# A change to a kernel

A Trainium2 kernel in raw Bass. Each change is traced through the code before it is run; then its result is given, and at the end why.

## The inputs

The reference program's inputs, by name, type and shape:

~~~text
x: float32 [2, 2048, 512]
ctx_1024: float32 [2, 154, 512]
itok_BxS2_4_31999: int32 [2, 154]
ctxb_2048x64: float32 [2, 154, 64]
mask_BxS2_ik0: int32 [2, 154]
L0_xattn_A: float32 [64, 64]
L0_xattn_Bmat: float32 [512, 64]
L0_xattn_Cmat: float32 [64, 512]
L0_xattn_W_in: float32 [512, 512]
L0_xattn_b_in: float32 [512]
L0_xattn_W_qkv: float32 [1536, 512]
L0_xattn_b_qkv: float32 [1536]
L0_xattn_W_o: float32 [512, 512]
L0_xattn_b_o: float32 [512]
L0_xattn_W_prog: float32 [512, 64]
L0_xattn_b_prog: float32 [512]
L0_xattn_g1: float32 [512]
L0_xattn_beta1: float32 [512]
L0_xattn_g2: float32 [512]
L0_xattn_beta2: float32 [512]
L1_xattn_Wq: float32 [512, 1024]
L1_xattn_bq: float32 [1024]
L1_xattn_Wk: float32 [512, 1024]
L1_xattn_bk: float32 [1024]
L1_xattn_Wv: float32 [512, 1024]
L1_xattn_bv: float32 [1024]
L1_xattn_Wo: float32 [1024, 512]
L1_xattn_bo: float32 [512]
L1_xattn_gamma: float32 [512]
L1_xattn_beta: float32 [512]
~~~

## The kernel

This version passes the check below. Parts that the changes do not touch are left out, as marked.

~~~python
from collections import Counter
from contextlib import ExitStack
import concourse.bass as bass
from concourse import mybir
F32 = mybir.dt.float32
F32R = mybir.dt.float32r
I32 = mybir.dt.int32
ALU = mybir.AluOpType
ACT = mybir.ActivationFunctionType
AX_X = mybir.AxisListType.X
P = 128
D = 512
KC = D // P
BATCH, SEQ = 2, 2048
TOKENS = BATCH * SEQ
BLOCK = 512
TILES = BLOCK // P
NBLK = TOKENS // BLOCK
BLK_PER_BATCH = SEQ // BLOCK
SLOTS = 2 * TILES
KEYS = 154
MAIN = P
REM = KEYS - MAIN
GAP = 32
CW = 2 * MAIN + 2 * GAP
HD = 64
PAIRW = 2 * KEYS
SECOND = MAIN + GAP
PW = SECOND + KEYS
STATE = 64
EPS = 1e-5
SCALE = 1.0 / 8.0
MASKED = 3.0e38
NO_KEY = 2.0e38
CHUNK = 16
CHUNKS = SEQ // CHUNK
ROUNDS = 2
SETTLED = 2.0 ** -18
def load_row(row):
    return row.rearrange("(a n) -> a n", a=1).broadcast_to([P, row.shape[0]])
PREV, CUR, NEXT = -1, 0, 1
TURN, AHEAD, VALUES, LOW_X, LOW_CAT, FILL, DRAIN, REFILL, STORE = range(9)
def layer0_places():
    steps = TILES * KC
    put = [(g - 2, AHEAD, "S", g) for g in range(steps)] + [(g, TURN, "PT", g) for g in range(steps)]
    put += [(g + 1, VALUES, "PV", g) for g in range(steps)]
    for t in range(TILES):
        end = KC * (t + 1)
        put += [(end, DRAIN, "ON", t), (end + 1, REFILL, "OT", t), (end + 2, LOW_CAT, "OL", t), (end + 3, FILL, "WO", t),
                (end + 4, DRAIN, "RD", t), (end + 5, DRAIN, "RN", t), (end + 5, STORE, "ST", t),
                (end + 7, REFILL, "YT", t), (end + 8, LOW_CAT, "YL", t), (end + 9, FILL, "U", t)]
    for j, (load, norm, turn) in enumerate(((0, 0, 1), (0, 1, 3), (1, 5, 6), (5, 8, 9))):
        put += [(load - steps, STORE, "LD", j), (norm - steps, STORE, "LN", j)]
        put += [(turn - steps, FILL, "XT", j), (turn + 1 - steps, LOW_X, "XL", j)]
    put += [(g, FILL, "Q", c) for c, g in enumerate((10 - steps, 12 - steps, 14 - steps, 0))]
    return steps, put
def layer1_places():
    pairs = 2 * KC
    steps = TILES * pairs
    put = [(g - 2, AHEAD, "S", g) for g in range(steps)] + [(g, TURN, "PT", g) for g in range(steps)]
    put += [(g + 1, VALUES, "PV", g) for g in range(steps)]
    for o in range(2 * TILES):
        end = KC * (o + 1)
        put += [(end, DRAIN, "ON", o), (end + 1, REFILL, "OT", o), (end + 2, LOW_CAT, "OL", o), (end + 3, FILL, "WO", o)]
        if o % 2:
            put += [(end + 4, DRAIN, "RD", o // 2), (end + 5, DRAIN, "RN", o // 2), (end + 7, STORE, "ST", o // 2)]
    for j, (load, add, turn) in enumerate(((0, 4, 5), (0, 6, 7), (0, 8, 9), (7, 11, 12))):
        put += [(load - steps, STORE, "LD", j), (j - steps, TURN, "HS", j), (add - steps, FILL, "SS", j)]
        put += [(turn - steps, FILL, "XT", j), (turn + 1 - steps, LOW_X, "XL", j)]
    put += [(g, FILL, "Q", c) for c, g in enumerate((13 - steps, 17 - steps, 21 - steps, 25 - steps, 29 - steps, 0, 2, 4))]
    return steps, put
class Plan:
    def __init__(self, steps, put):
        self.steps, self.put = steps, sorted(put, key=lambda x: (x[0], x[1]))
    def start(self):
        return [(kind, NEXT, idx) for step, _, kind, idx in self.put if step < 0]
    def items(self, first=False, last=False):
        at = []
        for rel in (PREV, CUR, NEXT):
            if (rel == PREV and first) or (rel == NEXT and last):
                continue
            for step, phase, kind, idx in self.put:
                here = step + rel * self.steps
                if 0 <= here < self.steps:
                    at.append((here, phase, kind, rel, idx))
        return [(kind, rel, idx) for _, _, kind, rel, idx in sorted(at, key=lambda x: (x[0], x[1]))]
    def end(self):
        return [(kind, CUR, idx) for step, _, kind, idx in self.put if step >= self.steps]
ALSO = {"SS": ("T", "drained"), "XT": ("T",), "OT": ("T",), "YT": ("T",),
        "XL": ("split", "drained"), "OL": ("split", "drained"), "YL": ("split", "drained"),
        "Q": ("G",), "U": ("G", "cat_read"), "WO": ("cat_read",)}
def counted(items, par):
    n = Counter()
    for kind, rel, idx in items:
        n[kind] += 1
        n.update(ALSO.get(kind, ()))
        if kind in ("LD", "ST"):
            n[kind, TILES * ((par + rel) % 2) + idx] += 1
    return n
class Item:
    def __init__(self, kind, blk, par, idx, seen, per=None, trip=0):
        self.kind, self.blk, self.par, self.idx = kind, blk, par, idx
        self.seen, self.per, self.trip = Counter(seen), per or {}, trip
    def done(self, x):
        return self.seen[x] + (self.per[x] * self.trip if self.per.get(x) else 0)
    def side(self, x):
        assert self.per.get(x, 0) % 2 == 0
        return self.seen[x] % 2
    @property
    def batch(self):
        return self.blk // BLK_PER_BATCH
    @property
    def tile(self):
        return self.blk * TILES + self.idx
    @property
    def slot(self):
        return TILES * self.par + self.idx
def walk(eng, plan):
    base = Counter()
    def straight(some, n, par):
        for kind, rel, idx in some:
            yield Item(kind, n + rel, (par + rel) % 2, idx, base)
            base.update(counted([(kind, rel, idx)], par))
    yield from straight(plan.start(), -1, 1)
    yield from straight(plan.items(first=True), 0, 0)
    body = plan.items()
    trips = (NBLK - 2) // 2
    per = counted(body, 1) + counted(body, 0)
    with eng.Fori(0, trips, 1) as i:
        seen = Counter(base)
        for half in range(2):
            n, par = 2 * i + (1 + half), (1 + half) % 2
            for kind, rel, idx in body:
                yield Item(kind, n + rel, (par + rel) % 2, idx, seen, per, i)
                seen.update(counted([(kind, rel, idx)], par))
    for x in per:
        base[x] += per[x] * trips
    yield from straight(plan.items(last=True), NBLK - 1, (NBLK - 1) % 2)
    yield from straight(plan.end(), NBLK - 1, (NBLK - 1) % 2)
def after(eng, sem, value):
    if isinstance(value, int) and value <= 0:
        return
    eng.wait_ge(sem, value)
class Chain:
    def __init__(self, eng, sem):
        self.eng, self.sem, self.n = eng, sem, 0
    def then(self, ins):
        self.n += 1
        ins.then_inc(self.sem, 1)
        self.eng.wait_ge(self.sem, self.n)
def product(nc, out, stationary, moving, start, stop):
    (sh, sl), (mh, ml) = stationary, moving
    nc.tensor.matmul(out, sh, mh, start=start, stop=False)
    nc.tensor.matmul(out, sh, ml, start=False, stop=False)
    return nc.tensor.matmul(out, sl, mh, start=False, stop=stop)
def build(nc, a, y_dram):
    scratch = nc.dram_tensor("x1_dram", (TOKENS, D), F32, kind="Internal").ap()
    with ExitStack() as ctx:
        sb, sem = makers(nc, ctx)
        keep = dict(
            ident=sb("ident", [P, P], F32),
            hu=sb("hu", [P, BATCH, 1 + SEQ], F32),
            aa=sb("aa", [P, STATE], F32),
            cc=sb("cc", [P, D], F32),
            bank=[ctx.enter_context(nc.psum_tensor(f"bank{i}", [P, 512], F32)) for i in range(8)],
        )
        with ExitStack() as c0:
            sb0, _ = makers(nc, c0)
            l0 = attention_tensors(sb0, "0", KC)
            l0 |= dict(
                wu=[sb0(f"wu_{x}", [P, KC, P], F32R) for x in ("high", "low")],
                ubias=sb0("ubias", [P, 1], F32),
                mod=sb0("mod", [P, BATCH, D], F32),
            )
            with ExitStack() as cp:
                prepare_layer0(nc, cp, sem, a, keep, l0)
            with ExitStack() as cw:
                run_layer(nc, cw, sem, 0, keep, l0, a["x"], scratch)
        with ExitStack() as c1:
            sb1, _ = makers(nc, c1)
            l1 = attention_tensors(sb1, "1", 2 * KC)
            l1 |= dict(
                mask=sb1("mask", [P, BATCH, 2, KEYS], F32),
                gamma=sb1("gamma", [P, D], F32),
                beta=sb1("beta", [P, D], F32),
            )
            with ExitStack() as cs:
                scan_and_prepare_layer1(nc, cs, sem, a, keep, l1)
            with ExitStack() as cw:
                run_layer(nc, cw, sem, 1, keep, l1, scratch, y_dram)
def makers(nc, ctx):
    sb = lambda name, shape, dt: ctx.enter_context(nc.sbuf_tensor(name, shape, dt))
    sem = lambda name: ctx.enter_context(nc.semaphore(name))
    return sb, sem
def attention_tensors(sb, tag, pairs):
    width = pairs * P
    return dict(
        pairs=pairs,
        wq=[sb(f"wq{tag}_{x}", [P, KC, width], F32R) for x in ("high", "low")],
        wo=[sb(f"wo{tag}_{x}", [P, pairs, D], F32R) for x in ("high", "low")],
        nbq=sb(f"nbq{tag}", [P, pairs], F32),
        kbd=sb(f"kbd{tag}", [P, BATCH, pairs, PAIRW], F32),
        vm=sb(f"vm{tag}", [P, BATCH, width], F32),
        vr=sb(f"vr{tag}", [P, BATCH, pairs, P], F32),
        bo=sb(f"bo{tag}", [P, D], F32),
    )
def evacuate_keys(nc, bank, l, u, bias):
    for e, (main, rem) in enumerate(((0, MAIN), (KEYS + REM, KEYS))):
        rows = slice(HD * e, HD * e + HD)
        nc.scalar.activation(l["kbd"][rows, :, u, main:main + MAIN],
                             bank[rows, 0:2 * MAIN].rearrange("p (b k) -> p b k", b=BATCH),
                             ACT.Identity, bias=bias[rows])
        last = nc.scalar.activation(l["kbd"][rows, :, u, rem:rem + REM],
                                    bank[rows, 2 * MAIN:CW].rearrange("p (b k) -> p b k", b=BATCH)[:, :, 0:REM],
                                    ACT.Identity, bias=bias[rows])
    return last
def evacuate_values(nc, bank, l, group, col):
    if group < BATCH:
        return nc.scalar.activation(l["vm"][:, group, col:col + D], bank[:], ACT.Copy)
    first = col // P
    for b in range(BATCH):
        for e in range(2):
            src = bank[GAP * b:GAP * b + REM, :].rearrange("p (u e d) -> p u e d", e=2, d=HD)[:, :, e, :]
            last = nc.scalar.activation(l["vr"][GAP * e:GAP * e + REM, b, first:first + D // P,
                                                HD * e:HD * e + HD], src, ACT.Copy)
    return last
def context_columns(group):
    return slice(group * MAIN, group * MAIN + (MAIN if group < BATCH else 2 * GAP))
def context_transposes(nc, bank, src, group, ident):
    w = MAIN if group < BATCH else 2 * GAP
    for k in range(KC):
        last = nc.tensor.transpose(bank[:, w * k:w * k + w], src[0:w, group, P * k:P * k + P], ident[0:w, 0:w])
    return last
def split_weight(nc, dve, l_pair, src, done):
    high, low = l_pair
    nc.vector.tensor_copy(high, src).then_inc(done[0], 1)
    done[1] += 1
    dve.wait_ge(done[0], done[1])
    nc.vector.tensor_tensor(low, src, high.bitcast(F32), ALU.subtract).then_inc(done[0], 1)
    done[1] += 1
def prepare_layer0(nc, ctx, sem, a, keep, l0):
    sb, _ = makers(nc, ctx)
    bank, ident = keep["bank"], keep["ident"]
    NQKV = 3 * KC
    nat = sb("nat", [P, NQKV + KC, D], F32)
    g1, b1 = sb("g1_row", [P, D], F32), sb("beta1_row", [P, D], F32)
    wt = sb("wt", [P, 4, KC, D], F32)
    product_out = sb("product_out", [P, D], F32)
    vbo = sb("values_bias_through_wo", [P, D], F32)
    wb = sb("wb", [P, NQKV], F32)
    bqkv = sb("bqkv_col", [P, NQKV], F32)
    wbias = sb("wbias", [P, NQKV], F32)
    vb_wide = sb("vb_wide", [P, KC, P], F32)
    cx, cxn = sb("cx", [P, 3, D], F32), sb("cxn", [P, 3, D], F32)
    ct = sb("cnT", [P, KC, CW], F32)
    stats, mv = sb("ctx_stats", [P, 3, 6], F32), sb("ctx_mv", [P, 3, 2], F32)
    half, rstd = sb("ctx_minus_half", [P, 3], F32), sb("ctx_rstd", [P, 3], F32)
    win, bm = sb("win", [P, KC, D], F32), sb("bm", [P, KC, P], F32)
    wur, wug = sb("wu_raw", [P, KC, P], F32), sb("wu_scaled", [P, KC, P], F32)
    g2, b2, b_in = sb("g2_col", [P, KC], F32), sb("beta2_col", [P, KC], F32), sb("b_in_col", [P, KC], F32)
    a2 = sb("a2", [STATE, 2 * STATE], F32)
    pp, ppr = sb("pp", [P, BATCH, 64], F32), sb("pp_rem", [P, BATCH, 64], F32)
    wp, wpt = sb("wprog", [P, KC, 64], F32), sb("wprogT", [64, D], F32)
    bp = sb("bprog_row", [P, D], F32)
    ones = sb("ones", [P, P], F32)
    mean, mean_wide = sb("mean", [64, BATCH], F32), sb("mean_wide", [64, BATCH, P], F32)
    ctx_in, row_in, small_in, win_in = sem("p_ctx_in"), sem("p_row_in"), sem("p_small_in"), sem("p_win_in")
    w_in = [sem(f"p_w_in{i}") for i in range(4)]
    padded, zeroed, consts, pool_step = sem("p_padded"), sem("p_zeroed"), sem("p_consts"), sem("p_pool_step")
# ... lines 270 to 275 left out
    jobs += [("aa", 0), ("wprogT", 0), ("mean", 0), ("wu", 0), ("ubias", 0), ("mod", 0), ("mod", 1), ("bo", 0)]
    after_job = {job: n + 1 for n, job in enumerate(jobs)}
    rows_order = list(range(KC, NQKV)) + list(range(KC))
    after_row = {r: n + 1 for n, r in enumerate(rows_order)}
    SMALL = 16 * 14
    block = ctx.enter_context(nc.Block())
    @block.sync
    def _(sp):
        sp.wait_ge(padded, 1)
        for b in range(BATCH):
            sp.dma_start(cx[:, b, :], a["ctx"][b, 0:MAIN, :]).then_inc(ctx_in, 16)
            sp.dma_start(cx[GAP * b:GAP * b + REM, 2, :], a["ctx"][b, MAIN:KEYS, :]).then_inc(ctx_in, 16)
        sp.dma_start(g1[:], load_row(a["g1"])).then_inc(row_in, 16)
        sp.dma_start(b1[:], load_row(a["beta1"])).then_inc(row_in, 16)
        wqkv = a["W_qkv"].rearrange("(m r p) n -> m p r n", p=P, r=KC)
        for m in (1, 2, 0):
            sp.dma_start(nat[:, KC * m:KC * m + KC, :], wqkv[m]).then_inc(w_in[m], 16)
        sp.dma_start(nat[:, NQKV:, :], a["W_o"].rearrange("(r p) n -> p r n", p=P)).then_inc(w_in[3], 16)
    @block.scalar
    def _(act):
# ... lines 296 to 309 left out
        act.dma_start(win[:], a["W_in"].rearrange("(c p) n -> p c n", p=P)).then_inc(win_in, 16)
        for n, (kind, i) in enumerate(jobs):
            act.wait_ge(filled, n + 1)
            x = bank[n % 8]
# ... lines 314 to 367 left out
    def _(dve):
# ... lines 369 to 371 left out
        for g in range(3):
            w = MAIN if g < BATCH else 2 * GAP
            step.then(nc.vector.bn_stats(stats[0:w, g, :], cx[0:w, g, :]))
            step.then(nc.vector.bn_aggr(mv[0:w, g, :], stats[0:w, g, :]))
        nc.vector.tensor_scalar(mv[:, :, 1], mv[:, :, 1], EPS, None, ALU.add).then_inc(ctx_stats, 1)
        dve.wait_ge(row_in, 32)
        for r in rows_order:
            dve.wait_ge(w_in[r // KC], 16)
            step.then(nc.vector.tensor_tensor_reduce(out=product_out[:], in0=nat[:, r, :], in1=b1[:], scale=1.0,
                                                     scalar=0.0, op0=ALU.mult, op1=ALU.add,
                                                     accum_out=wb[:, r:r + 1]))
            nc.vector.tensor_tensor(nat[:, r, :], nat[:, r, :], g1[:], ALU.mult).then_inc(scaled, 1)
            if r == NQKV - 1:
                dve.wait_ge(small_in, SMALL)
                nc.vector.tensor_tensor(wbias[:, KC:], bqkv[:, KC:], wb[:, KC:], ALU.add).then_inc(biases, 1)
        step.then(nc.vector.tensor_tensor(wbias[:, 0:KC], bqkv[:, 0:KC], wb[:, 0:KC], ALU.add))
        nc.vector.tensor_scalar(l0["nbq"][:], wbias[:, 0:KC], -SCALE, None, ALU.mult)
        dve.wait_ge(consts, 2)
# ... lines 390 to 407 left out
        for b in range(BATCH):
            dve.wait_ge(drained, after_job["mod", b])
            nc.vector.tensor_tensor(l0["mod"][:, b, :], l0["mod"][:, b, :], bp[:], ALU.add)
        dve.wait_ge(drained, after_job["bo", 0])
        nc.vector.tensor_tensor(l0["bo"][:], l0["bo"][:], vbo[:], ALU.add)
    @block.tensor
    def _(pe):
        pe.wait_ge(consts, 2)
        for n, (kind, i) in enumerate(jobs):
            after(pe, drained, n - 7)
            x = bank[n % 8]
# ... lines 419 to 470 left out
def scan_and_prepare_layer1(nc, ctx, sem, a, keep, l1):
    sb, _ = makers(nc, ctx)
    bank, ident, hu, aa = keep["bank"], keep["ident"], keep["hu"], keep["aa"]
    U = l1["pairs"]
    W = U * P
# ... lines 476 to 491 left out
    jobs += [("values", (g, half)) for half in range(W // D) for g in range(3)] + [("bo", 0)]
    after_job = {job: n + 1 for n, job in enumerate(jobs)}
    SMALL = 16 * (4 + 7)
    SCAN_STEPS = ROUNDS * CHUNK
    before = hu[:, :, 0:SEQ].rearrange("p b (c s) -> p b c s", s=CHUNK)
# ... lines 497 to 519 left out
    def _(pool):
        nc.gpsimd.memset(cx[0:2 * GAP, 2, :], 0.0).then_inc(padded, 1)
        nc.gpsimd.memset(ones[:], 1.0).then_inc(consts, 1)
        nc.gpsimd.memset(l1["kbd"][:], 0.0).then_inc(zeroed, 1)
        nc.gpsimd.memset(l1["vr"][:], 0.0).then_inc(zeroed, 1)
    @block.tensor
    def _(pe):
        def scan_step(t, s):
            for b in range(BATCH):
                pe.wait_ge(h_ready, BATCH * s + b + 1)
                nc.tensor.matmul(bank[b][0:STATE, 0:CHUNKS], aa[:], before[:, b, :, bass.ds(t, 1)],
                                 start=True, stop=True).then_inc(z_ready, 1)
# ... lines 532 to 539 left out
        with pe.If(unsettled > 0):
            with pe.Fori(0, CHUNKS - ROUNDS, 1) as r:
                with pe.Fori(0, CHUNK, 1) as t:
                    scan_step(t, r * CHUNK + t + SCAN_STEPS)
        for n, (kind, i) in enumerate(jobs):
            after(pe, drained, n - 7)
            x = bank[n % 8]
# ... lines 547 to 572 left out
    def _(act):
        def scan_step(t, s):
            for b in range(BATCH):
                act.wait_ge(z_ready, BATCH * s + b + 1)
                nc.scalar.activation(state[0:STATE, b, :, bass.ds(t, 1)], bank[b][0:STATE, 0:CHUNKS].unsqueeze(2),
                                     ACT.Silu).then_inc(h_ready, 1)
# ... lines 579 to 587 left out
        with act.If(unsettled > 0):
            with act.Fori(0, CHUNKS - ROUNDS, 1) as r:
                with act.Fori(0, CHUNK, 1) as t:
                    scan_step(t, r * CHUNK + t + SCAN_STEPS)
        for n, (kind, i) in enumerate(jobs):
            act.wait_ge(filled, n + 1)
            x = bank[n % 8]
# ... lines 595 to 609 left out
    def _(dve):
# ... lines 611 to 619 left out
        step.then(nc.vector.tensor_scalar(l1["nbq"][:], l1["nbq"][:], -SCALE, None, ALU.mult))
        for h, (dst, src, n) in enumerate(((0, 0, KEYS), (REM, 0, MAIN), (0, MAIN, REM))):
            nc.vector.tensor_scalar(l1["mask"][:, :, min(h, 1), dst:dst + n], mask_in[:, :, src:src + n], 0, MASKED,
                                    ALU.is_equal, ALU.mult)
# ... lines 624 to 631 left out
        step.then(nc.vector.tensor_scalar(diff[:], diff[:], limit[:], None, ALU.is_le))
        nc.vector.tensor_reduce(good[:], diff[:].rearrange("p b c -> p (b c)"), AX_X, ALU.add).then_inc(goods_ready, 1)
        dve.wait_ge(goods_summed, 1)
        nc.vector.tensor_scalar(flag[:], bank[2][0:1, 0:1], float(STATE * BATCH * CHUNKS) - 0.5, None,
# ... lines 636 to 640 left out
        dve.wait_ge(drained, after_job["bo", 0])
        nc.vector.tensor_tensor(l1["bo"][:], l1["bo"][:], vbo[:], ALU.add)
def run_layer(nc, ctx, sem, layer, keep, l, src_dram, dst_dram):
    sb, _ = makers(nc, ctx)
    name = lambda x: f"{x}_l{layer}"
    U = l["pairs"]
# ... lines 647 to 667 left out
    S, PT, O, T, G, W = keep["bank"][0:2], keep["bank"][2], keep["bank"][3], keep["bank"][4:6], keep["bank"][6], keep["bank"][7]
# ... lines 669 to 685 left out
    def _(sp):
        for it in walk(sp, plan):
            if it.kind == "LD":
                if layer == 0:
                    after(sp, s["out_ready"], it.done("RN"))
                else:
                    after(sp, slot_out[it.slot], 16 * it.done(("ST", it.slot)))
                sp.dma_start(ring[:, it.slot, :], src_dram[rows(it), :]).then_inc(slot_in[it.slot], 16)
            elif it.kind == "ST":
                sp.wait_ge(s["out_ready"], it.done("ST") + 1)
                if layer == 0:
                    sp.dma_start(dst_dram[rows(it), :], out[:, it.idx % 2, :]).then_inc(slot_out[it.idx % 2], 16)
# ... lines 698 to 702 left out
    def _(pe):
        def transposes(it, chunk):
            after(pe, s["T_drained"], it.done("T") - 1)
            for k in range(KC):
                last = nc.tensor.transpose(T[it.side("T")][:, P * k:P * k + P], chunk(k), ident[:])
            last.then_inc(s[it.kind + "_filled"], 1)
        for it in walk(pe, plan):
            if it.kind == "SS":
                pe.wait_ge(s["hs_ready"], it.done("SS") + 1)
                after(pe, s["T_drained"], it.done("T") - 1)
                nc.tensor.matmul(T[it.side("T")][:], hs[:, it.idx, :], cc[:], start=True, stop=True).then_inc(
                    s["SS_filled"], 1)
            elif it.kind == "XT":
                if layer == 0:
                    pe.wait_ge(s["tile_normed"], it.done("XT") + 1)
                    transposes(it, lambda k: xn[:, it.idx % 2, P * k:P * k + P])
                else:
# ... lines 720 to 737 left out
            elif it.kind == "PT":
                pe.wait_ge(s["probs_ready"], it.done("PT") + 1)
                after(pe, s["pt_drained"], it.done("PT"))
                side = it.idx % 2
                for n, col in enumerate((0, SECOND + REM, MAIN)):
                    last = nc.tensor.transpose(PT[:, P * n:P * n + P], probs[:, side, col:col + P], ident[:])
                last.then_inc(s["pt_filled"], 1)
# ... lines 745 to 760 left out
            elif it.kind == "WO":
# ... lines 762 to 769 left out
                last.then_inc(s["cat_used"], 1)
            elif it.kind == "YT":
                pe.wait_ge(s["out_normed"], it.done("YT") + 1)
                transposes(it, lambda k: yn[:, P * k:P * k + P])
            elif it.kind == "U":
# ... lines 775 to 781 left out
    def _(act):
        bank_T = [t[:].rearrange("p (k c) -> p k c", k=KC) for t in T]
        act.wait_ge(s["pads"], 4)
        for it in walk(act, plan):
            if it.kind in ("XT", "OT", "YT"):
                act.wait_ge(s[it.kind + "_filled"], it.done(it.kind) + 1)
                if it.kind == "XT":
                    after(act, s["G_filled"], it.done("Q"))
                    dst = xt[0][:, :, P * it.idx:P * it.idx + P]
# ... lines 791 to 813 left out
    def _(dve):
        bank_T = [t[:].rearrange("p (k c) -> p k c", k=KC) for t in T]
        def statistics(which, x, step, count, ready):
            nc.vector.bn_stats(stats[:, which, :], x).then_inc(step, 1)
            dve.wait_ge(step, count + 1)
            dve.sem_inc(s["passed_dve"], 1)
            nc.vector.bn_aggr(mv[:, which, :], stats[:, which, :]).then_inc(ready, 1)
        for it in walk(dve, plan):
# ... lines 822 to 825 left out
            elif it.kind == "SS":
                dve.wait_ge(slot_in[it.slot], 16 * it.done(("LD", it.slot)))
                dve.wait_ge(s["SS_filled"], it.done("SS") + 1)
                nc.vector.tensor_tensor(ring[:, it.slot, :], T[it.side("T")][:], ring[:, it.slot, :], ALU.add).then_inc(s["T_drained"], 1)
            elif it.kind in ("XL", "OL", "YL"):
                dve.wait_ge(s["T_high"], it.done("split") + 1)
                high, low = ([x[:, :, P * it.idx:P * it.idx + P] for x in xt] if it.kind == "XL" else [x[:] for x in cat])
                nc.vector.tensor_tensor(low, bank_T[it.side("drained")], high.bitcast(F32), ALU.subtract).then_inc(s["T_drained"], 1)
            elif it.kind == "S":
# ... lines 835 to 846 left out
                else:
                    for h in range(2):
                        cols = bank_S[:, KEYS * h:KEYS * h + KEYS]
                        last = nc.vector.tensor_tensor_reduce(out=cols, in0=cols, in1=mask[:, h, :], scale=1.0, scalar=NO_KEY,
                                                              op0=ALU.add, op1=ALU.min, accum_out=least[:, it.idx % 4, h:h + 1])
                    last.then_inc(s["least_ready"], 1)
            elif it.kind == "PT":
# ... lines 854 to 856 left out
            elif it.kind == "ON":
# ... lines 858 to 860 left out
                nc.vector.tensor_tensor(heads[:].rearrange("p (h d) -> p h d", d=HD), O[:].rearrange("p (h d) -> p h d", d=HD),
                                        inv[:].unsqueeze(2).to_broadcast([P, 2 * KC, HD]), ALU.mult).then_inc(s["heads_ready"], 1)
            elif it.kind == "RD":
                tile, x = it.done("RD"), ring[:, it.slot, :]
                dve.wait_ge(s["cat_used"], it.done("cat_read"))
                dve.wait_ge(s["bias_added"], tile + 1)
                nc.vector.tensor_tensor(x, W[:], x, ALU.add).then_inc(s["W_drained"], 1)
            elif it.kind == "RN":
                tile, x = it.done("RN"), ring[:, it.slot, :]
                dve.wait_ge(s["W_drained"], tile + 1)
                after(dve, s["out_normed"], tile)
                statistics(1, x, s["out_step"], tile, s["out_stats"])
    @block.gpsimd
    def _(pool):
# ... lines 875 to 878 left out
        def normalised(which, out, x, step, count, done):
            nc.gpsimd.tensor_tensor(rstd[:, which, :], mv[:, which, :], fix[:, 0, :], ALU.add).then_inc(step, 1)
            pool.wait_ge(step, 4 * count + 1)
            nc.gpsimd.tensor_tensor(rstd[:, which, 1:2], rstd[:, which, 1:2], fix[:, 1, 1:2], ALU.pow).then_inc(step, 1)
# ... lines 883 to 887 left out
            if layer == 0:
                after(pool, *((s["YT_filled"], it.done("RN")) if which else (s["XT_filled"], it.done("LN") - 1)))
            pool.sem_inc(s["passed_pool"], 1)
            nc.gpsimd.tensor_scalar(out, x, rstd[:, which, 1:2], rstd[:, which, 0:1], ALU.mult, ALU.add).then_inc(done, 1)
        for it in walk(pool, plan):
            if it.kind == "LN":
# ... lines 894 to 896 left out
                pool.wait_ge(s["tile_normed"], it.done("LN") + 1)
                nc.gpsimd.tensor_tensor(x, x, l["bo"][:], ALU.add).then_inc(s["bias_added"], 1)
            elif it.kind == "HS":
                after(pool, s["SS_filled"], it.done("SS"))
                nc.gpsimd.tensor_copy(hs[:, it.idx, :], hu_flat[:, hu_cols(it)]).then_inc(s["hs_ready"], 1)
            elif it.kind == "XT" and layer == 1:
                x = ring[:, it.slot, :]
                pool.wait_ge(s["XT_filled"], it.done("XT") + 1)
                nc.gpsimd.tensor_tensor(x, x, l["bo"][:], ALU.add).then_inc(s["bias_added"], 1)
            elif it.kind == "RN":
                tile, x = it.done("RN"), ring[:, it.slot, :]
                pool.wait_ge(s["out_stats"], tile + 1)
                normalised(1, yn[:] if layer == 0 else x, x, s["out_rstd"], tile, s["out_normed"])
                pool.wait_ge(s["out_normed"], tile + 1)
                if layer == 0:
                    after(pool, slot_out[it.idx % 2], (2 * it.blk + it.idx // 2) * 16)
                    pool.sem_inc(s["passed_pool"], 1)
                    nc.gpsimd.tensor_tensor(out[:, it.idx % 2, :], x, l["mod"][:].rearrange("p b n -> p (b n)")[:, bass.ds(it.batch * D, D)],
                                            ALU.add).then_inc(s["out_ready"], 1)
                else:
                    nc.gpsimd.tensor_tensor(x, x, l["gamma"][:], ALU.mult).then_inc(s["out_pool"], 1)
                    pool.wait_ge(s["out_pool"], tile + 1)
                    nc.gpsimd.tensor_tensor(x, x, l["beta"][:], ALU.add).then_inc(s["out_ready"], 1)
_INS = {
    "x": "x", "ctx": "ctx_1024", "pp": "ctxb_2048x64", "mask": "mask_BxS2_ik0",
# ... lines 922 to 928 left out
def kernel(**inputs):
# ... lines 930 to 935 left out
    for short, name in _INS.items():
# ... lines 937 to 940 left out
        args[short] = nc.dram_tensor(f"in_{short}_dram", x.shape, _mybir.dt.from_np(x.dtype), kind="ExternalInput").ap()
    y = nc.dram_tensor("y_dram", (TOKENS, D), _mybir.dt.float32, kind="ExternalOutput").ap()
# ... lines 943 to 946 left out
~~~

## The check

Each version is built for the chip and then run in the instruction-level simulator with its race detector on. The run must end, and the outputs must be finite and agree with the reference within bounds. A version can fail by a data race, a semaphore race, a deadlock, NaN or inf, wrong values, a read of memory that it has not written, or a refusal by the build. The simulator fills memory that was never written with NaN and refuses most reads of bytes that still belong to an earlier tile.

## Change 1, to the kernel above

~~~diff
--- before.py
+++ after.py
@@ -47,12 +47,12 @@
     for t in range(TILES):
         end = KC * (t + 1)
         put += [(end, DRAIN, "ON", t), (end + 1, REFILL, "OT", t), (end + 2, LOW_CAT, "OL", t), (end + 3, FILL, "WO", t),
-                (end + 4, DRAIN, "RD", t), (end + 5, DRAIN, "RN", t), (end + 5, STORE, "ST", t),
-                (end + 7, REFILL, "YT", t), (end + 8, LOW_CAT, "YL", t), (end + 9, FILL, "U", t)]
-    for j, (load, norm, turn) in enumerate(((0, 0, 1), (0, 1, 3), (1, 5, 6), (5, 8, 9))):
+                (end + 5, DRAIN, "RD", t), (end + 6, DRAIN, "RN", t), (end + 6, STORE, "ST", t),
+                (end + 7, REFILL, "YT", t), (end + 9, LOW_CAT, "YL", t), (end + 9, DRAIN, "U", t)]
+    for j, (load, norm, turn) in enumerate(((0, 1, 2), (0, 2, 3), (2, 4, 6), (6, 8, 10))):
         put += [(load - steps, STORE, "LD", j), (norm - steps, STORE, "LN", j)]
         put += [(turn - steps, FILL, "XT", j), (turn + 1 - steps, LOW_X, "XL", j)]
-    put += [(g, FILL, "Q", c) for c, g in enumerate((10 - steps, 12 - steps, 14 - steps, 0))]
+    put += [(g, FILL, "Q", c) for c, g in enumerate((12 - steps, 13 - steps, 14 - steps, 0))]
     return steps, put
 def layer1_places():
     pairs = 2 * KC
@@ -63,8 +63,8 @@
         end = KC * (o + 1)
         put += [(end, DRAIN, "ON", o), (end + 1, REFILL, "OT", o), (end + 2, LOW_CAT, "OL", o), (end + 3, FILL, "WO", o)]
         if o % 2:
-            put += [(end + 4, DRAIN, "RD", o // 2), (end + 5, DRAIN, "RN", o // 2), (end + 7, STORE, "ST", o // 2)]
-    for j, (load, add, turn) in enumerate(((0, 4, 5), (0, 6, 7), (0, 8, 9), (7, 11, 12))):
+            put += [(end + 5, DRAIN, "RD", o // 2), (end + 5, DRAIN, "RN", o // 2), (end + 7, STORE, "ST", o // 2)]
+    for j, (load, add, turn) in enumerate(((0, 3, 6), (0, 6, 8), (0, 8, 10), (7, 11, 12))):
         put += [(load - steps, STORE, "LD", j), (j - steps, TURN, "HS", j), (add - steps, FILL, "SS", j)]
         put += [(turn - steps, FILL, "XT", j), (turn + 1 - steps, LOW_X, "XL", j)]
     put += [(g, FILL, "Q", c) for c, g in enumerate((13 - steps, 17 - steps, 21 - steps, 25 - steps, 29 - steps, 0, 2, 4))]
~~~

### Trace

1. The diff, hunk by hunk.
- `layer0_places`, per-tile: RD moves to end+5, RN and ST to end+6, YL to end+9, U to end+9 in phase DRAIN. Touches W, ring, `yn`, `out`, T banks, `cat`, G.
- `layer0_places`, load/norm/turn: LD 0,0,2,6; LN 1,2,4,8; XT 2,3,6,10. Touches ring slots, `xn`, T banks, `xt`.
- Layer 0 Q: steps 12, 13, 14, 0. Touches G.
- `layer1_places`: RD moves to end+5, beside RN.
- Layer 1 load/add/turn: SS 3,6,8,11; XT 6,8,10,12; XL 7,9,11,13. Touches T banks and `T_drained`.

2. Layer 0 T banks: do fills and drains keep one order? In a middle block of 16 steps the fills run OT3'(1), XT0(2), XT1(3), YT2'(3), OT0(5), XT2(6), YT3'(7), OT1(9), XT3(10), YT0(11), OT2(13), YT1(15). After YL1'(1) clears the previous YT1', the drains run OL3'(2), XL0(3), XL1(4), YL2'(5), OL0(6), XL2(7), YL3'(9), OL1(10), XL3(11), YL0(13), OL2(14), YL1(17). The orders match. PE's `done("T") - 1` always names an earlier drain, for example YT2' needs XL0, phase LOW_X of the same step.

3. Layer 0 `cat`: U0 is at 13 DRAIN(6), YL0 at 13 LOW_CAT(4), OT2 at 13 REFILL(7). The low half precedes U and the refill follows it. WO1 at 11 FILL precedes YT0 at 11 REFILL. RD1 and U0 tie at (13, DRAIN); the stable sort puts U0 first, so `done("cat_read")` includes it on every engine.

4. Layer 0 ring and `yn`: RN2' falls at step 2 DRAIN, LD2 at step 2 STORE; RN3' at 6, LD3 at 6. `after(sp, s["out_ready"], it.done("RN"))` thus covers both. RN k at 10+4k follows YT k-1 at 7+4k and precedes YT k at 11+4k. `xn` has two halves: LN2(4) follows XT0(2), LN3(8) follows XT1(3). These orders hold.

5. Layer 0 Q and W: XL3 at 11 precedes Q0 at 12; S0 for the next block is at 14, S1 at 15 after Q1 at 13. RD0(9) lies between WO0(7) and WO1(11). No backward dependence appears in the printed lines.

6. Layer 1 RD and RN: both at 13, 21, 29, 5. Put order leaves RD first. The next WO is at end+7, after the drain. HS3 is at step 3 TURN, before SS0 at step 3 FILL, so its wait on `done("SS")` closes.

7. Layer 1 T banks, start section. SS fills and drains at one item: DVE reads `T[it.side("T")]` and increments `T_drained`. XL uses `bank_T[it.side("drained")]`. Is an SS ever between an XT and its XL? XT0 and SS1 both sit at (6-32, FILL). XT0 has j=0 and SS1 has j=1, so the stable sort gives XT0, SS1, then XL0 at 7-32.

8. Counts by hand: SS0 is fill 0 and drains to 1. XT0 is fill 1, bank side 1. SS1 is fill 2, side 0, and drains to 2. At XL0 `seen["drained"]` is 2, so `side("drained")` is 0, while the x transpose is in side 1. XL0 computes SS1's product minus XT0's high half. The queries then use high plus low, near the SS1 product instead of x. XT1 is fill 3, side 1; SS2 drains to 4; XL1 reads side 0, wrong again. XL2 has drained=5 for fill 5 and is right.

9. Before the diff SS1 was at 6, XT0 at 5 and XL0 at 6 LOW_X, before FILL, so drained equalled the fill index. A middle block repeats the fault: XT0=n and SS1=n+1, with XL0 reading side n+1. Every block gets two tiles with a wrong low part.

10. Can the same inversion race? XT1=n+2, SS2=n+3, OT1=n+4 asks for `T_drained` of n+3, which SS2's drain supplies before XL1. OT1 overwrites the bank from which ScalarE copies XT1. A `probs_ready` wait could order that copy, but where ScalarE issues the exponentials is left out. XT's own waits in layer 1 are also partly left out. The PSUM page of the Trainium skill says a TensorE write beside a ScalarE read of one bank collides, so a race is possible but not established.

11. XL0's wrong read itself is ordered: DVE waited on `SS_filled`, and the next fill of that side, SS2, asks for XL0's drain. The bank holds finite written data, so no NaN or unwritten read follows.

12. Ranking: the wrong bank side in XL0 and XL1 is certain on every schedule and corrupts the layer 1 queries finitely. The missing cover for ScalarE's copy is possible and would appear earlier as a race. Wrong values are the forecast, with a race as the runner-up.

Verdict before the run: it gives wrong values (chance of passing: 3 in 100).

### Result

The version failed with a data race.

~~~text
PsumBankConflict: PSUM bank conflict (core 0): PE WRITE(bank4) and the earlier Activation READ(bank4) both use PSUM bank 4, partitions 0-31, and nothing orders them: the earlier instruction is Activation instruction #629 and engine PE is only synchronized with Activation instructions through #626.
Prior Instruction I-9357 : ACT Activation wait:S[G_filled_l1]>=8 out=[dt.float32r@xT_high_l1_set+128:[[2048, 128], [512, 4], [1, 128]]] in=[dt.float32@bank4_set:[[512, 128], [1, 512]], 0, 1, 0] func=ActivationFunctionType.Copy  update:S[T_high_l1]++1
Current Instruction I-6273 :  PE Matmult wait:S[T_drained_l1]>=13 out=[dt.float32@bank4_set:[[512, 128], [1, 128]]] in=[dt.float32@ident_set:[[128, 128], [1, 128]], dt.float32@heads_l1_set:[[512, 128], [1, 128]]] start_tensor_calc=True stop_tensor_calc=True is_transpose=True tile_size=(128, 128) tile_position=(0, 0) 
~~~

## Trying a fix

Step 10 found this. PE's `T_drained_l1` wait for 13 belongs to OT1, fill 14 on bank4 in the first block. SS2 supplies drain 13 before XL1, so Activation #629, XT1's copy, stays uncovered. SS1 and SS2 must each follow the preceding XL.

~~~diff
--- before.py
+++ after.py
@@ -65,5 +65,5 @@
         if o % 2:
             put += [(end + 5, DRAIN, "RD", o // 2), (end + 5, DRAIN, "RN", o // 2), (end + 7, STORE, "ST", o // 2)]
-    for j, (load, add, turn) in enumerate(((0, 3, 6), (0, 6, 8), (0, 8, 10), (7, 11, 12))):
+    for j, (load, add, turn) in enumerate(((0, 3, 6), (0, 7, 8), (0, 9, 10), (7, 11, 12))):
         put += [(load - steps, STORE, "LD", j), (j - steps, TURN, "HS", j), (add - steps, FILL, "SS", j)]
         put += [(turn - steps, FILL, "XT", j), (turn + 1 - steps, LOW_X, "XL", j)]
~~~

SS1 at 7 FILL follows XL0 at 7 LOW_X, and SS2 at 9 FILL follows XL1. Fills and drains then run OT0, XT0, SS1, XT1, SS2, OT1, XT2, SS3, XT3 in one order, so both the race and the wrong sides of step 8 go. Each XT still follows its SS by a step. The remaining risk is a left-out wait, or wrong values from layer 0 that the race hid; both look small. Chance of passing: 88 in 100.

The patched version passed the check.

The pass agrees with the single T order that the try lists with SS1 and SS2 moved. The patch cures the fault and keeps every position the change set; it gives up those two adds' extra step before their XTs. "must each follow the preceding XL" is false: SS1 at 5 and SS2 at 7, before XT0 and XT1, would also keep fills and drains in one order by the same count, though that placing was not run. "by a step" is false for XT0, three steps after SS0. Not run on a chip.

## Why change 1 failed

The rule comes from the code: one `T_drained` count protects two alternating banks, so drains have to come in the order of the fills. Before the change, SS1 and SS2 each fell after the preceding `XL` by phase at one step, and SS3 followed XL2 by a step, so `done("T") - 1` named the right bank's drain.

On a chip, the PSUM page calls a TensorE write beside a ScalarE read of one bank and quadrant a collision, and the wrong sides corrupt values anyway (not run).

The trace in hindsight. Steps 7 and 8 reached the root cause, and step 10 named the exact pair. The error is in the ranking of step 12; step 10's close holds for the printed lines alone, but was given too much weight. A possible `probs_ready` cover, resting on left-out lines, was taken as enough to call the race merely possible, and the later comparison of values was put first. A race stops the run before outputs are compared, as step 12 itself half says.

The printed code showed that the wait meant to protect the bank no longer did; that made a race the better forecast.

The wrong-side read of steps 8 and 9 stands by the arithmetic but was not run to a value. The patched version does not have it.

To carry over. When a schedule edit moves items that share alternating banks and one drain counter, list fills and drains with same-step ties resolved. If a drain overtakes an earlier fill's drain and no other wait covers that fill's readers, expect the bank race to be reported first. Where a drain also picks its bank by the count, as `XL` does here, it can read the wrong bank as well.
